# Filler matmuls on TensorE ahead of the first two layer-0 accumulations, written to spare columns of a PSUM tensor

A Trainium2 kernel in raw Bass, reviewed for correctness before it was run.

## The reference

~~~python
import numpy as np
import jax
import jax.numpy as jnp
def _softmax(x, axis=-1):
    return jax.nn.softmax(x, axis=axis)
def _gelu(x):
    return jax.nn.gelu(x, approximate=True)
def _silu(x):
    return jax.nn.silu(x)
def _sigmoid(x):
    return jax.nn.sigmoid(x)
def _layernorm(x, axis=-1, eps=1e-05):
    m = jnp.mean(x, axis=axis, keepdims=True)
    v = jnp.var(x, axis=axis, keepdims=True)
    return (x - m) / jnp.sqrt(v + eps)
def _scatter_add(tgt, idx, src, axis=0):
    return tgt.at[idx].add(src)
def _segment_sum(src, seg, n):
    return jax.ops.segment_sum(src, seg, n)
kernel_name = 'mk_dlrm_tower_d1_rec_r8_8037b9'
def setup_inputs(seed: int=0):
    np.random.seed(seed)
    _w = jnp.asarray
    def _rec_inputs():
        import jax
        import jax.numpy as jnp
        _tk = jax.random.key(seed)
        dense_ctx = jax.random.normal(jax.random.fold_in(_tk, 190), (512, 16), jnp.float32)
        ids = jnp.stack([jax.random.randint(jax.random.fold_in(_tk, 200 + f), (512,), 0, v, jnp.int32) for f, v in enumerate([12500, 1000, 1250, 1250, 12500, 1000, 12500, 1250, 125000, 1250, 1250, 12500, 1250, 12500, 1250, 125000, 125000, 125000, 1250, 12500, 12500, 12500, 125000, 12500, 1000, 12500, 1250, 1000, 12500, 1250, 1250, 12500, 1250, 12500, 125000, 1000, 1250, 12500, 1250, 1250])], axis=1)
        tbl_0 = 0.05 * jax.random.normal(jax.random.fold_in(_tk, 500 + 0), (12500, 32), jnp.float32)
        tbl_1 = 0.05 * jax.random.normal(jax.random.fold_in(_tk, 500 + 1), (1000, 32), jnp.float32)
        tbl_2 = 0.05 * jax.random.normal(jax.random.fold_in(_tk, 500 + 2), (1250, 32), jnp.float32)
        tbl_3 = 0.05 * jax.random.normal(jax.random.fold_in(_tk, 500 + 3), (1250, 32), jnp.float32)
        tbl_4 = 0.05 * jax.random.normal(jax.random.fold_in(_tk, 500 + 4), (12500, 32), jnp.float32)
        tbl_5 = 0.05 * jax.random.normal(jax.random.fold_in(_tk, 500 + 5), (1000, 32), jnp.float32)
        tbl_6 = 0.05 * jax.random.normal(jax.random.fold_in(_tk, 500 + 6), (12500, 32), jnp.float32)
        tbl_7 = 0.05 * jax.random.normal(jax.random.fold_in(_tk, 500 + 7), (1250, 32), jnp.float32)
        tbl_8 = 0.05 * jax.random.normal(jax.random.fold_in(_tk, 500 + 8), (125000, 32), jnp.float32)
        tbl_9 = 0.05 * jax.random.normal(jax.random.fold_in(_tk, 500 + 9), (1250, 32), jnp.float32)
        tbl_10 = 0.05 * jax.random.normal(jax.random.fold_in(_tk, 500 + 10), (1250, 32), jnp.float32)
        tbl_11 = 0.05 * jax.random.normal(jax.random.fold_in(_tk, 500 + 11), (12500, 32), jnp.float32)
        tbl_12 = 0.05 * jax.random.normal(jax.random.fold_in(_tk, 500 + 12), (1250, 32), jnp.float32)
        tbl_13 = 0.05 * jax.random.normal(jax.random.fold_in(_tk, 500 + 13), (12500, 32), jnp.float32)
        tbl_14 = 0.05 * jax.random.normal(jax.random.fold_in(_tk, 500 + 14), (1250, 32), jnp.float32)
        tbl_15 = 0.05 * jax.random.normal(jax.random.fold_in(_tk, 500 + 15), (125000, 32), jnp.float32)
        tbl_16 = 0.05 * jax.random.normal(jax.random.fold_in(_tk, 500 + 16), (125000, 32), jnp.float32)
        tbl_17 = 0.05 * jax.random.normal(jax.random.fold_in(_tk, 500 + 17), (125000, 32), jnp.float32)
        tbl_18 = 0.05 * jax.random.normal(jax.random.fold_in(_tk, 500 + 18), (1250, 32), jnp.float32)
        tbl_19 = 0.05 * jax.random.normal(jax.random.fold_in(_tk, 500 + 19), (12500, 32), jnp.float32)
        tbl_20 = 0.05 * jax.random.normal(jax.random.fold_in(_tk, 500 + 20), (12500, 32), jnp.float32)
        tbl_21 = 0.05 * jax.random.normal(jax.random.fold_in(_tk, 500 + 21), (12500, 32), jnp.float32)
        tbl_22 = 0.05 * jax.random.normal(jax.random.fold_in(_tk, 500 + 22), (125000, 32), jnp.float32)
        tbl_23 = 0.05 * jax.random.normal(jax.random.fold_in(_tk, 500 + 23), (12500, 32), jnp.float32)
        tbl_24 = 0.05 * jax.random.normal(jax.random.fold_in(_tk, 500 + 24), (1000, 32), jnp.float32)
        tbl_25 = 0.05 * jax.random.normal(jax.random.fold_in(_tk, 500 + 25), (12500, 32), jnp.float32)
        tbl_26 = 0.05 * jax.random.normal(jax.random.fold_in(_tk, 500 + 26), (1250, 32), jnp.float32)
        tbl_27 = 0.05 * jax.random.normal(jax.random.fold_in(_tk, 500 + 27), (1000, 32), jnp.float32)
        tbl_28 = 0.05 * jax.random.normal(jax.random.fold_in(_tk, 500 + 28), (12500, 32), jnp.float32)
        tbl_29 = 0.05 * jax.random.normal(jax.random.fold_in(_tk, 500 + 29), (1250, 32), jnp.float32)
        tbl_30 = 0.05 * jax.random.normal(jax.random.fold_in(_tk, 500 + 30), (1250, 32), jnp.float32)
        tbl_31 = 0.05 * jax.random.normal(jax.random.fold_in(_tk, 500 + 31), (12500, 32), jnp.float32)
        tbl_32 = 0.05 * jax.random.normal(jax.random.fold_in(_tk, 500 + 32), (1250, 32), jnp.float32)
        tbl_33 = 0.05 * jax.random.normal(jax.random.fold_in(_tk, 500 + 33), (12500, 32), jnp.float32)
        tbl_34 = 0.05 * jax.random.normal(jax.random.fold_in(_tk, 500 + 34), (125000, 32), jnp.float32)
        tbl_35 = 0.05 * jax.random.normal(jax.random.fold_in(_tk, 500 + 35), (1000, 32), jnp.float32)
        tbl_36 = 0.05 * jax.random.normal(jax.random.fold_in(_tk, 500 + 36), (1250, 32), jnp.float32)
        tbl_37 = 0.05 * jax.random.normal(jax.random.fold_in(_tk, 500 + 37), (12500, 32), jnp.float32)
        tbl_38 = 0.05 * jax.random.normal(jax.random.fold_in(_tk, 500 + 38), (1250, 32), jnp.float32)
        tbl_39 = 0.05 * jax.random.normal(jax.random.fold_in(_tk, 500 + 39), (1250, 32), jnp.float32)
        _rk = jax.random.fold_in(_tk, 7)
        W_top1 = 0.049029 * jax.random.normal(jax.random.fold_in(_tk, 801), (416, 512), jnp.float32)
        W_top2 = 0.0441942 * jax.random.normal(jax.random.fold_in(_tk, 802), (512, 256), jnp.float32)
        W_top3 = 0.0625 * jax.random.normal(jax.random.fold_in(_tk, 803), (256, 1), jnp.float32)
        b_top1 = jnp.zeros((512,), jnp.float32)
        b_top2 = jnp.zeros((256,), jnp.float32)
        return (dense_ctx, ids, tbl_0, tbl_1, tbl_2, tbl_3, tbl_4, tbl_5, tbl_6, tbl_7, tbl_8, tbl_9, tbl_10, tbl_11, tbl_12, tbl_13, tbl_14, tbl_15, tbl_16, tbl_17, tbl_18, tbl_19, tbl_20, tbl_21, tbl_22, tbl_23, tbl_24, tbl_25, tbl_26, tbl_27, tbl_28, tbl_29, tbl_30, tbl_31, tbl_32, tbl_33, tbl_34, tbl_35, tbl_36, tbl_37, tbl_38, tbl_39, W_top1, b_top1, W_top2, b_top2, W_top3)
    dense_ctx, ids, tbl_0, tbl_1, tbl_2, tbl_3, tbl_4, tbl_5, tbl_6, tbl_7, tbl_8, tbl_9, tbl_10, tbl_11, tbl_12, tbl_13, tbl_14, tbl_15, tbl_16, tbl_17, tbl_18, tbl_19, tbl_20, tbl_21, tbl_22, tbl_23, tbl_24, tbl_25, tbl_26, tbl_27, tbl_28, tbl_29, tbl_30, tbl_31, tbl_32, tbl_33, tbl_34, tbl_35, tbl_36, tbl_37, tbl_38, tbl_39, W_top1, b_top1, W_top2, b_top2, W_top3 = _rec_inputs()
    def _L0_rec_setup():
        import jax, jax.numpy as jnp
        import numpy as np
        LAYER_SIZES = [200, 200, 200]
        key = jax.random.key(seed)
        ks = jax.random.split(key, 7)
        B, F, D = (256, 40, 32)
        field_nums = [F, 100, 100]
        inp = {'inputs': jax.random.normal(ks[0], (B, F, D), dtype=jnp.float32)}
        for i, size in enumerate(LAYER_SIZES):
            fan_in = field_nums[i] * F
            inp[f'W{i}'] = jax.random.normal(ks[1 + 2 * i], (size, fan_in), dtype=jnp.float32) * (1.0 / np.sqrt(fan_in))
            inp[f'b{i}'] = jnp.zeros((size,), dtype=jnp.float32)
        return inp
    _L0_rec_all = _L0_rec_setup()
    _L0_rec_in = {k: v for k, v in _L0_rec_all.items() if k in ('W0', 'b0', 'W1', 'b1', 'W2', 'b2')}
    del _L0_rec_all
    return {'dense_ctx': dense_ctx, 'ids': ids, 'tbl_0': tbl_0, 'tbl_1': tbl_1, 'tbl_2': tbl_2, 'tbl_3': tbl_3, 'tbl_4': tbl_4, 'tbl_5': tbl_5, 'tbl_6': tbl_6, 'tbl_7': tbl_7, 'tbl_8': tbl_8, 'tbl_9': tbl_9, 'tbl_10': tbl_10, 'tbl_11': tbl_11, 'tbl_12': tbl_12, 'tbl_13': tbl_13, 'tbl_14': tbl_14, 'tbl_15': tbl_15, 'tbl_16': tbl_16, 'tbl_17': tbl_17, 'tbl_18': tbl_18, 'tbl_19': tbl_19, 'tbl_20': tbl_20, 'tbl_21': tbl_21, 'tbl_22': tbl_22, 'tbl_23': tbl_23, 'tbl_24': tbl_24, 'tbl_25': tbl_25, 'tbl_26': tbl_26, 'tbl_27': tbl_27, 'tbl_28': tbl_28, 'tbl_29': tbl_29, 'tbl_30': tbl_30, 'tbl_31': tbl_31, 'tbl_32': tbl_32, 'tbl_33': tbl_33, 'tbl_34': tbl_34, 'tbl_35': tbl_35, 'tbl_36': tbl_36, 'tbl_37': tbl_37, 'tbl_38': tbl_38, 'tbl_39': tbl_39, 'W_top1': W_top1, 'b_top1': b_top1, 'W_top2': W_top2, 'b_top2': b_top2, 'W_top3': W_top3, 'L0_rec_W0': _L0_rec_in['W0'], 'L0_rec_b0': _L0_rec_in['b0'], 'L0_rec_W1': _L0_rec_in['W1'], 'L0_rec_b1': _L0_rec_in['b1'], 'L0_rec_W2': _L0_rec_in['W2'], 'L0_rec_b2': _L0_rec_in['b2']}
def reference(dense_ctx, ids, tbl_0, tbl_1, tbl_2, tbl_3, tbl_4, tbl_5, tbl_6, tbl_7, tbl_8, tbl_9, tbl_10, tbl_11, tbl_12, tbl_13, tbl_14, tbl_15, tbl_16, tbl_17, tbl_18, tbl_19, tbl_20, tbl_21, tbl_22, tbl_23, tbl_24, tbl_25, tbl_26, tbl_27, tbl_28, tbl_29, tbl_30, tbl_31, tbl_32, tbl_33, tbl_34, tbl_35, tbl_36, tbl_37, tbl_38, tbl_39, W_top1, b_top1, W_top2, b_top2, W_top3, L0_rec_W0, L0_rec_b0, L0_rec_W1, L0_rec_b1, L0_rec_W2, L0_rec_b2):
    import jax
    import jax.numpy as jnp
    def _L0_rec_ref(inputs, W0, b0, W1, b1, W2, b2):
        import jax, jax.numpy as jnp
        import numpy as np
        LAYER_SIZES = [200, 200, 200]
        params = [(W0, b0), (W1, b1), (W2, b2)]
        B, F, D = inputs.shape
        h = inputs
        outs = []
        n_layers = len(params)
        for i, (W, bias) in enumerate(params):
            x = jnp.einsum('bhd,bmd->bhmd', h, inputs).reshape(B, -1, D)
            y = jax.nn.relu(jnp.einsum('oi,bid->bod', W, x) + bias[None, :, None])
            if i != n_layers - 1:
                h, direct = jnp.split(y, 2, axis=1)
            else:
                direct = y
            outs.append(direct)
        result = jnp.concatenate(outs, axis=1)
        return result.sum(-1)
    e = jnp.stack([tbl_0[ids[:, 0]], tbl_1[ids[:, 1]], tbl_2[ids[:, 2]], tbl_3[ids[:, 3]], tbl_4[ids[:, 4]], tbl_5[ids[:, 5]], tbl_6[ids[:, 6]], tbl_7[ids[:, 7]], tbl_8[ids[:, 8]], tbl_9[ids[:, 9]], tbl_10[ids[:, 10]], tbl_11[ids[:, 11]], tbl_12[ids[:, 12]], tbl_13[ids[:, 13]], tbl_14[ids[:, 14]], tbl_15[ids[:, 15]], tbl_16[ids[:, 16]], tbl_17[ids[:, 17]], tbl_18[ids[:, 18]], tbl_19[ids[:, 19]], tbl_20[ids[:, 20]], tbl_21[ids[:, 21]], tbl_22[ids[:, 22]], tbl_23[ids[:, 23]], tbl_24[ids[:, 24]], tbl_25[ids[:, 25]], tbl_26[ids[:, 26]], tbl_27[ids[:, 27]], tbl_28[ids[:, 28]], tbl_29[ids[:, 29]], tbl_30[ids[:, 30]], tbl_31[ids[:, 31]], tbl_32[ids[:, 32]], tbl_33[ids[:, 33]], tbl_34[ids[:, 34]], tbl_35[ids[:, 35]], tbl_36[ids[:, 36]], tbl_37[ids[:, 37]], tbl_38[ids[:, 38]], tbl_39[ids[:, 39]]], axis=1)
    z = _L0_rec_ref(e, L0_rec_W0, L0_rec_b0, L0_rec_W1, L0_rec_b1, L0_rec_W2, L0_rec_b2)
    z = z.reshape(z.shape[0], -1)
    h = jnp.concatenate([z, dense_ctx], axis=1)
    h = jnp.maximum(h @ W_top1 + b_top1, 0.0)
    h = jnp.maximum(h @ W_top2 + b_top2, 0.0)
    y = h @ W_top3
    return y
_drawn_inputs = setup_inputs
def setup_inputs(seed=0):
    import zlib
    import numpy as np
    out = dict(_drawn_inputs(seed))
    spreads = {'b_top1': (0.0, 2.0),
     'b_top2': (0.0, 2.0),
     'L0_rec_b0': (0.0, 0.302),
     'L0_rec_b1': (0.0, 0.588),
     'L0_rec_b2': (0.0, 0.8)}
    factors = {'tbl_0': 8.0,
     'tbl_1': 8.0,
     'tbl_2': 8.0,
     'tbl_3': 8.0,
     'tbl_4': 8.0,
     'tbl_5': 8.0,
     'tbl_6': 8.0,
     'tbl_7': 8.0,
     'tbl_8': 8.0,
     'tbl_9': 8.0,
     'tbl_10': 8.0,
     'tbl_11': 8.0,
     'tbl_12': 8.0,
     'tbl_13': 8.0,
     'tbl_14': 8.0,
     'tbl_15': 8.0,
     'tbl_16': 8.0,
     'tbl_17': 8.0,
     'tbl_18': 8.0,
     'tbl_19': 8.0,
     'tbl_20': 8.0,
     'tbl_21': 8.0,
     'tbl_22': 8.0,
     'tbl_23': 8.0,
     'tbl_24': 8.0,
     'tbl_25': 8.0,
     'tbl_26': 8.0,
     'tbl_27': 8.0,
     'tbl_28': 8.0,
     'tbl_29': 8.0,
     'tbl_30': 8.0,
     'tbl_31': 8.0,
     'tbl_32': 8.0,
     'tbl_33': 8.0,
     'tbl_34': 8.0,
     'tbl_35': 8.0,
     'tbl_36': 8.0,
     'tbl_37': 8.0,
     'tbl_38': 8.0,
     'tbl_39': 8.0,
     'L0_rec_W0': 8.0,
     'L0_rec_W1': 8.0,
     'L0_rec_W2': 6.346,
     'dense_ctx': 8.0}
    for name, (base, spread) in spreads.items():
        noise = np.random.default_rng([zlib.crc32(name.encode()), seed]).standard_normal(out[name].shape)
        drawn = base * np.exp(spread * noise) if base else spread * noise
        out[name] = jnp.asarray(drawn.astype(out[name].dtype))
    for name, factor in factors.items():
        out[name] = (out[name] * factor).astype(out[name].dtype)
    return out
~~~

## The kernel before

This version passed the check below.

Parts that the change does not touch are left out, as marked.

~~~python
from collections import namedtuple
from contextlib import ExitStack
import numpy as np
import concourse.bass as bass
from concourse import mybir
F32 = mybir.dt.float32
F32R = mybir.dt.float32r
I32 = mybir.dt.int32
ALU = mybir.AluOpType
ACT = mybir.ActivationFunctionType
FIELDS = 40
DIM = 32
LAYER = 200
HALF = LAYER // 2
DENSE = 16
TOP1, TOP2 = 512, 256
COLS = 256
BLOCK = COLS // DIM
CG = COLS // 128
DIM_HALF = DIM // CG
FLD_PART = 128 // (CG * BLOCK)
FLD_DMA = FIELDS // FLD_PART
SHIFTS = 3
TILES0 = (FIELDS // 2 + 1) // SHIFTS
PAIRS0 = SHIFTS * FIELDS
REPEATED = -(-(SHIFTS * TILES0 - 1) // FLD_PART)
ROWS_X = FIELDS + REPEATED * FLD_PART
HID_IN, FLD_IN = 25, 5
HID_OUT, FLD_OUT = HALF // HID_IN, FIELDS // FLD_IN
HID_MAIN = HID_IN - 1
MAIN = HID_MAIN * FLD_IN
PAIRS = HID_IN * FLD_IN
TILES = HID_OUT * FLD_OUT
GROUP = 4
FLD_HALVES = FLD_OUT // GROUP
GROUPS = TILES // GROUP
GROUPS0 = 2
TILE_BASE = (0, TILES0, TILES0 + TILES)
ALL_TILES = TILES0 + 2 * TILES
OPERAND_ROWS = (PAIRS0 + 1, PAIRS + 1, PAIRS + 1)
PRODUCT_RING, HEADS_RING = 6, 4
RING = 12
PREP_TILES = 5
EARLY_LOADS, AHEAD_LOADS = 5, 3
FIRST = 4
Q_PARTS = 4
Place = namedtuple("Place", "group ring slot parity")
def cin_kernel(nc, ids, table, w0a, w0b, w1, w2, dense_t, wt1z, wt1d, wt2, wt3, bt1, bt2,
               ident_in, sum16_in, ones_in, out):
    blocks = ids.shape[1] - 1
    batch = blocks * BLOCK
    duos = blocks // 2
    assert blocks >= 6
    last_groups = GROUPS0 + 2 * GROUPS
    def place(layer, block, odd=None):
        if odd is None:
            i = block + layer
            group = slot = 0
            for k in range(i):
                for lay, n in ((0, GROUPS0), (1, GROUPS), (2, GROUPS)):
                    if 0 <= k - lay < blocks:
                        group, slot = group + n, slot + 1
            for lay, n in ((0, GROUPS0), (1, GROUPS))[:layer]:
                if 0 <= i - lay < blocks:
                    group, slot = group + n, slot + 1
            return Place(group, group % RING, slot, slot % 2)
        at = place(layer, 4 + odd)
        return Place(block * last_groups + (at.group - (4 + odd) * last_groups), at.ring,
                     block * 3 + (at.slot - (4 + odd) * 3), at.parity)
    total_groups = blocks * last_groups
    total_slots = blocks * 3
    ctx = ExitStack()
    with ctx:
        def sb(name, shape, dt=F32):
            return ctx.enter_context(nc.sbuf_tensor(name, shape, dt))
        def ps(name, shape, dt=F32):
            return ctx.enter_context(nc.psum_tensor(name, shape, dt))
        def sem(name):
            return ctx.enter_context(nc.semaphore(name))
        x_rows = nc.dram_tensor("x_rows", [duos, 2 * ROWS_X, COLS], F32, kind="Internal").ap()
        with nc.sbuf_tensor("raw_weights", [128, ALL_TILES, 2 * LAYER], F32) as raw_weights:
            pass
        weights = sb("weights", [128, ALL_TILES, 2 * LAYER], F32R)
        x_pairs = sb("x_pairs", [128, 1 + TILES0, COLS])
        x_rep = sb("x_rep", [128, 2, FLD_OUT, COLS])
        hid_rep = [sb(f"hid_rep{n}", [128, HID_OUT, COLS]) for n in (1, 2)]
        with nc.sbuf_tensor("product", [128, PRODUCT_RING, GROUP, COLS], F32) as product:
            pass
        tails = sb("tails", [128, PRODUCT_RING, GROUP, COLS], F32R)
        heads = sb("heads", [128, HEADS_RING, GROUP, COLS], F32R)
        acc_copy = sb("acc_copy", [128, CG, 2 * LAYER])
        y_relu = sb("y_relu", [128, 2, CG, LAYER])
        y_fold = sb("y_fold", [128, 2, LAYER])
        hid = [sb(f"hid{n}", [HALF, COLS]) for n in (1, 2)]
        z_t = sb("z_t", [HALF + DENSE, Q_PARTS, batch])
        gathered = sb("gathered", [128, FIRST, FLD_DMA, DIM_HALF])
        rows_all = sb("rows_all", [128, blocks + 1, FLD_DMA], I32)
        marker = sb("marker", [1, blocks])
        ident = sb("ident", [128, 128])
        sum16 = sb("sum16", [128, BLOCK])
        wt3_sb = sb("wt3_sb", [128, TOP2 // 128])
        bt1_sb = sb("bt1_sb", [128, TOP1 // 128])
        bt2_sb = sb("bt2_sb", [128, TOP2 // 128])
        wt1z_sb = x_pairs[0:HALF + DENSE, :, :].rearrange("p a c -> p (a c)").rearrange(
            "p (q n) -> p q n", q=Q_PARTS)
        wt2_sb = hid_rep[0][:, :, :]
        top1_act = product[:, :, :, :].rearrange("p a b c -> p (a b c)")[:, 0:TOP1 // 128 * batch].rearrange(
            "p (t n) -> p t n", t=TOP1 // 128)
        top2_act = hid_rep[1][:, :, :].rearrange("p a c -> p (a c)")[:, 0:TOP2 // 128 * batch].rearrange(
            "p (t n) -> p t n", t=TOP2 // 128)
        y_row = acc_copy[0:1, :, :].rearrange("p a c -> p (a c)")[:, 0:batch]
        acc = ps("acc", [128, 2, CG, 512])
        hid_ps = ps("hid_ps", [128, 2, 512])
        z_ps = ps("z_ps", [128, 2, 512])
        ids_loaded = sem("ids_loaded")
        consts_loaded = sem("consts_loaded")
        swapped_loaded = [sem(f"swapped_loaded{n}") for n in range(2)]
        prep_added = sem("prep_added")
        weight_heads = sem("weight_heads")
        weight_tails = sem("weight_tails")
        ones_loaded = sem("ones_loaded")
        hid_ones_loaded = sem("hid_ones_loaded")
        rows_ready = sem("rows_ready")
        x_gathered = sem("x_gathered")
        first_gathered = [sem(f"first_gathered{b}") for b in range(FIRST)]
        x_stored = sem("x_stored")
        first_stored = [sem(f"first_stored{b}") for b in range(FIRST)]
        blocks_stored = sem("blocks_stored")
        pairs_loaded = sem("pairs_loaded")
        x_rep_loaded = [[sem(f"x_rep_loaded{p}{h}") for h in range(FLD_HALVES)] for p in range(2)]
        hid_loaded = [[sem(f"hid_loaded{n}{half}") for half in range(2)] for n in (1, 2)]
        products_made = sem("products_made")
        heads_made = sem("heads_made")
        tails_made = sem("tails_made")
        groups_used = sem("groups_used")
        acc_copied = sem("acc_copied")
        y_summed = sem("y_summed")
        halves_summed = sem("halves_summed")
        y_relued = sem("y_relued")
        y_folded = sem("y_folded")
        y_turned = sem("y_turned")
        z_copied = sem("z_copied")
        hid_copied = [sem("hid_copied1"), sem("hid_copied2")]
        top_loaded = sem("top_loaded")
        top2_loaded = sem("top2_loaded")
        top1_done = sem("top1_done")
        top1_relued = sem("top1_relued")
        top2_done = sem("top2_done")
        top2_relued = sem("top2_relued")
        y_done = sem("y_done")
        y_copied = sem("y_copied")
        out_stored = sem("out_stored")
        PAIR_DMAS = 1 + SHIFTS
        X_REP_DMAS = 1 + GROUP
        HID_PART = HID_OUT // 2
        CONSTS = 6
        GATHERS, STORES = 16 * FLD_DMA, 16 * 2
        prep = [(0, GROUP, w0a[:, 0:GROUP, :]), (GROUP, TILES0 - GROUP, w0a[:, GROUP:TILES0, :])]
        for layer, w in ((1, w1), (2, w2)):
            for t in range(0, TILES, PREP_TILES):
                k = min(PREP_TILES, TILES - t)
                prep.append((TILE_BASE[layer] + t, k, w[:, t:t + k, :]))
        split_until = [2, 2 + -(-TILES // PREP_TILES), len(prep)]
        prep_loaded = [sem(f"prep_loaded{n}") for n in range(len(prep))]
        def split_after(i, layer=None, q=None):
            w1 = list(range(split_until[0], split_until[1]))
            w2 = list(range(split_until[1], split_until[2]))
            if i == "start":
                return list(range(split_until[0])) + w1[:3]
            if (i, layer) == (0, 0):
                return w1[3:4]
            if (i, layer) == (1, 1):
                return w1[4 + q // 2:5 + q // 2] + (w2[q // 2 - 2:q // 2 - 1] if q >= GROUPS // 2 else [])
            if (i, layer) == (2, 1):
                return w2[2 + q // 2:] if q == GROUPS - 2 else w2[2 + q // 2:3 + q // 2]
            return []
        def raw(n):
            t, k, _ = prep[n]
            return raw_weights[:, t:t + k, LAYER:2 * LAYER]
        def swapped(n):
            t, k, _ = prep[n]
            flat = hid_rep[n][:, :, :].rearrange("p a c -> p (a c)")
            return flat[:, 0:k * LAYER].rearrange("p (t o) -> p t o", o=LAYER)
        def slots_of(i, odd):
            slots = [(layer, where(layer, i, odd), i - layer) for layer in range(3)]
            if odd is None:
                before = [(layer, where(layer, i - 1, None), i - 1 - layer) for layer in range(3)]
                before = ([x for x in before if x[1]] or [None])[-1]
            else:
                at = slots[0][1]
                before = (2, Place(at.group - GROUPS, (at.ring - GROUPS) % RING, at.slot - 1, 1 - at.parity), i - 3)
# ... lines 192 to 204 left out
        def where(layer, i, odd):
            if odd is None:
                return place(layer, i - layer) if 0 <= i - layer < blocks else None
            return place(layer, i - layer, (odd + layer) % 2)
# ... lines 209 to 229 left out
        def pairs_parts(duo, parity):
            parts = [(x_pairs[0:PAIRS0, 0, :],
                      block_rows(duo, parity, 0, FIELDS).unsqueeze(1).to_broadcast([FIELDS, SHIFTS, COLS]))]
            for j in range(SHIFTS):
                rows = block_rows(duo, parity, j, FIELDS)
                parts.append((x_pairs[j:PAIRS0:SHIFTS, 1:1 + TILES0, :],
                              bass.AP(tensor=rows.tensor, offset=rows.offset,
                                      ap=[[COLS, FIELDS], [SHIFTS * COLS, TILES0], [1, COLS]])))
            return parts
        @block.sync
        def _(sp):
            def load_pairs(duo, parity):
                for part in pairs_parts(duo, parity):
                    sp.dma_start(*part).then_inc(pairs_loaded, 16)
            sp.dma_start(rows_all[:, :, :], ids).then_inc(ids_loaded, 16)
            for n in range(2):
                t, k, _ = prep[n]
                sp.dma_start(swapped(n), w0b[:, t:t + k, :]).then_inc(swapped_loaded[n], 16)
            for dst, src in ((ident[:, :], ident_in), (sum16[:, :], sum16_in), (z_t[HALF:HALF + DENSE, 0, :], dense_t),
                             (wt3_sb[:, :], wt3), (bt1_sb[:, :], bt1), (bt2_sb[:, :], bt2)):
                sp.dma_start(dst, src).then_inc(consts_loaded, 16)
# ... lines 251 to 253 left out
            def load_x_rep(duo, parity, half):
# ... lines 255 to 259 left out
                rows = block_rows(duo, parity, half * GROUP * FLD_IN, FIELDS // FLD_HALVES)
                by_field = bass.AP(tensor=rows.tensor, offset=rows.offset,
                                   ap=[[COLS, FLD_IN], [FLD_IN * COLS, GROUP], [1, COLS]])
                sp.dma_start(x_rep[MAIN:PAIRS, parity, groups, :], by_field).then_inc(x_rep_loaded[parity][half], 16)
# ... lines 264 to 267 left out
            for part in pairs_parts(0, 0)[2:]:
                sp.dma_start(*part).then_inc(pairs_loaded, 16)
            sp.wait_ge(pairs_loaded, 16 * PAIR_DMAS)
            load_x_rep(0, 0, 0)
            sp.wait_ge(prep_added, 2)
# ... lines 273 to 279 left out
            def step(i, odd, duo=None):
                l0, l1, l2 = (where(layer, i, odd) for layer in range(3))
                whole = odd is not None
                parity = odd if whole else i % 2
                duo = duo if whole else i // 2
# ... lines 285 to 294 left out
                if not whole and i == 0:
                    load_x_rep(0, 0, 1)
                if not whole and 0 < i < blocks and l2 is None:
                    for half in range(FLD_HALVES):
                        load_x_rep(duo, parity, half)
                if whole or i < blocks:
                    if not whole:
                        sp.wait_ge(hid_copied[0], i + 1)
                    if l1 is not None:
                        sp.wait_ge(products_made, l1.group + GROUPS)
                    load_hid(0, (0, 2, 3) if not whole and i == 0 else range(HID_OUT))
                    for half in range(FLD_HALVES) if l2 is not None else ():
                        sp.wait_ge(products_made, l2.group + (half + 1) * HID_OUT)
                        load_x_rep(duo, parity, half)
                if l1 is not None:
                    sp.wait_ge(hid_copied[1], i)
                    if l2 is not None:
                        sp.wait_ge(products_made, l2.group + GROUPS)
                    load_hid(1)
# ... lines 314 to 368 left out
        def _(act):
# ... lines 370 to 391 left out
            for part in pairs_parts(0, 0)[:2]:
                act.dma_start(*part).then_inc(pairs_loaded, 16)
            act.wait_ge(first_gathered[1], GATHERS)
            for part in stored_parts(1, 1):
                act.dma_start(*part).then_inc(first_stored[1], 16)
            act.wait_ge(pairs_loaded, 16 * PAIR_DMAS)
            load_weights(split_until[0] + 4)
            def make_heads(layer, at, b, q):
# ... lines 400 to 417 left out
            def copy_turned(layer, at, b):
                act.wait_ge(y_turned, at.slot + 1)
                cols = slice(b * BLOCK, (b + 1) * BLOCK) if isinstance(b, int) else bass.ds(b * BLOCK, BLOCK)
                if layer < 2:
                    for half in range(2):
                        above_zero(act, hid_loaded[layer][half], b * (32 * HID_PART))
                    act.activation(hid[layer][:, :], hid_ps[0:HALF, layer, 0:COLS], ACT.Copy).then_inc(hid_copied[layer], 1)
                    act.activation(z_t[0:HALF, layer, cols], z_ps[0:HALF, at.parity, 0:BLOCK], ACT.Copy).then_inc(z_copied, 1)
                else:
                    act.activation(z_t[0:HALF, 2:4, cols],
                                   z_ps[0:HALF, at.parity, 0:2 * BLOCK].rearrange("p (q b) -> p q b", q=2),
                                   ACT.Copy).then_inc(z_copied, 1)
            def last_heads_and_results(slot, previous):
# ... lines 431 to 448 left out
            def step(i, odd):
# ... lines 450 to 467 left out
                elif l0:
                    make_heads(*l0, 0)
                    make_heads(*l0, 1)
                    if odd is None and i == 0:
                        load_weights(split_until[1])
                    split_heads(*(split_after(i, 0, 0) if odd is None else ()))
                def split_now(q):
                    return split_after(i, 1, q) if odd is None and l1 else ()
                split_heads(*split_now(0))
                for q in range(2) if first else ():
                    make_heads(*first, q)
                if odd is None and i == 1:
                    load_weights(split_until[1] + AHEAD_LOADS)
                if before:
# ... lines 482 to 530 left out
            act.wait_ge(y_done, 1)
            act.activation(y_row, z_ps[0:1, 0, 0:batch], ACT.Copy).then_inc(y_copied, 1)
        @block.vector
        def _(dve):
            dve.wait_ge(ids_loaded, 16)
            dve.tensor_tensor(rows_all[:, 0:blocks, :], rows_all[:, 0:blocks, :],
                              rows_all[:, blocks:blocks + 1, :].to_broadcast([128, blocks, FLD_DMA]), ALU.add).then_inc(rows_ready, 1)
            def split_tails(*chunks_now):
                for n in chunks_now:
                    t, k, _ = prep[n]
                    dve.wait_ge(weight_heads, n + 1)
                    dve.tensor_tensor(weights[:, t:t + k, LAYER:2 * LAYER], raw(n),
                                      weights[:, t:t + k, 0:LAYER].bitcast(F32), ALU.subtract).then_inc(weight_tails, 1)
            for n in range(2):
                dve.wait_ge(prep_loaded[n], 16)
                dve.wait_ge(swapped_loaded[n], 16)
                dve.tensor_tensor(raw(n), raw(n), swapped(n), ALU.add).then_inc(prep_added, 1)
            split_tails(*split_after("start"))
            def make_products(layer, at, q, b, parity):
                g, place0 = at.group + q, (at.ring + q) % PRODUCT_RING
                rows = OPERAND_ROWS[layer]
                out = product[0:rows, place0:place0 + 2, :, :]
                if layer == 0:
                    dve.wait_ge(pairs_loaded, (b + 1) * (16 * PAIR_DMAS))
                    first = x_pairs[0:rows, 0, :].unsqueeze(1).to_broadcast([rows, TILES0, COLS])
                    second = x_pairs[0:rows, 1:1 + TILES0, :]
                    out = out.rearrange("p a b c -> p (a b) c")[:, 0:TILES0, :]
                else:
                    half, hid_block = q // HID_OUT, q % HID_OUT
                    if q < HID_OUT:
                        dve.wait_ge(hid_loaded[layer - 1][hid_block // HID_PART], (b + 1) * (32 * HID_PART))
                    if q == 0 and isinstance(b, int) and b == 0:
                        dve.wait_ge(hid_ones_loaded, 16 * 2)
                    if hid_block == 0 and layer == 1:
                        if isinstance(b, int):
                            dve.wait_ge(x_rep_loaded[parity][half], (b // 2 + 1) * (16 * X_REP_DMAS))
                        else:
                            dve.wait_ge(x_rep_loaded[parity][half], (b - parity + 2) * (8 * X_REP_DMAS))
                    shape = [rows, 2, GROUP, COLS]
                    first = hid_rep[layer - 1][0:rows, hid_block:hid_block + 2, :].unsqueeze(2).to_broadcast(shape)
                    second = x_rep[0:rows, parity, half * GROUP:(half + 1) * GROUP, :].unsqueeze(1).to_broadcast(shape)
                above_zero(dve, groups_used, g - (PRODUCT_RING - 2))
                if q == 0 and isinstance(b, int) and b == 0:
                    tiles = ((0, GROUP), (GROUP, TILES0)) if layer == 0 else ((0, 1), (1, 2))
                    for a, z in tiles:
                        dve.tensor_tensor(out[:, a:z], first[:, a:z], second[:, a:z], ALU.mult).then_inc(products_made, 1)
                    return
                dve.tensor_tensor(out, first, second, ALU.mult).then_inc(products_made, 2)
            def make_tails(layer, q, g, ring):
                tiles, rows = group_tiles(layer, q), OPERAND_ROWS[layer]
                dve.wait_ge(heads_made, g + 1)
                dve.tensor_tensor(tails[0:rows, ring % PRODUCT_RING, 0:tiles, :],
                                  product[0:rows, ring % PRODUCT_RING, 0:tiles, :],
                                  heads[0:rows, ring % HEADS_RING, 0:tiles, :].bitcast(F32),
                                  ALU.subtract).then_inc(tails_made, 1)
            previous = [None]
            def sum_halves(layer, at, b):
                dve.wait_ge(acc_copied, at.slot + 1)
                dve.tensor_tensor(acc_copy[:, :, 0:LAYER], acc_copy[:, :, 0:LAYER], acc_copy[:, :, LAYER:2 * LAYER],
                                  ALU.add).then_inc(halves_summed, 1)
            def fold(layer, at, b):
                first = HALF if layer < 2 else 0
                dve.wait_ge(y_relued, at.slot + 1)
                above_zero(dve, y_turned, at.slot - 1)
                dve.tensor_tensor(y_fold[:, at.parity, first:LAYER], y_relu[:, at.parity, 0, first:LAYER],
                                  y_relu[:, at.parity, 1, first:LAYER],
                                  ALU.add).then_inc(y_folded, 1)
            def make_previous_tails(g, ring, between=None):
                layer, q = previous[0]
                make_tails(layer, q, g - 2, (ring - 2) % RING)
                if between:
                    fold(*between)
                make_tails(layer, q + 1, g - 1, (ring - 1) % RING)
                previous[0] = None
            def step(i, odd):
                before, l0, l1, l2 = slots_of(i, odd)
                first, second = (l1, l2) if l1 else (l2, None)
                for layer in range(3):
                    at = where(layer, i, odd)
                    if at is None:
                        continue
                    parity = (i - layer) % 2 if odd is None else (odd + layer) % 2
                    for q in range(0, (GROUPS, GROUPS0)[layer == 0], 2):
                        last_turn = odd is None and i == blocks and layer == 2
                        if last_turn and q == 4:
                            sum_halves(*first)
                        make_products(layer, at, q, i - layer, parity)
                        if last_turn and q == 4:
                            fold(*first)
                        between = None
                        if first and layer == first[0] and q == 4 and before and before[0] > 0:
                            between = before
                        if second and layer == second[0] and q == 6 and not last_turn:
                            between = first
                        if previous[0]:
                            make_previous_tails(at.group + q, at.ring + q, between)
                            if l0 and first and layer == first[0] and q == 6:
                                fold(*l0)
                        previous[0] = (layer, q)
                        if odd is None and (i == 0 or i == 1 and (layer, q) in ((0, 0), (1, 0))):
                            make_previous_tails(at.group + 2, at.ring + 2)
                        if odd is None:
                            split_tails(*split_after(i, layer, q))
                if odd is None and i == 0:
                    sum_halves(*l0)
                    fold(*l0)
            dve.wait_ge(ones_loaded, 16 * 2)
            iterations(dve, step)
            make_previous_tails(total_groups, total_groups)
            sum_halves(2, place(2, blocks - 1), blocks - 1)
            fold(2, place(2, blocks - 1), blocks - 1)
        @block.tensor
        def _(pe):
            pe.wait_ge(consts_loaded, 16 * CONSTS)
            def accumulate(layer, at, b, q):
                g, ring = at.group + q, (at.ring + q) % RING
                rows, last_q = OPERAND_ROWS[layer], (GROUPS, GROUPS0)[layer == 0] - 1
                if isinstance(b, int) and b == 0:
                    pe.wait_ge(weight_tails, split_until[0] + q - 1 if layer == 0 else
                               split_until[layer - 1] + (GROUP * q + GROUP - 1) // PREP_TILES + 1)
                if q == 0:
                    above_zero(pe, acc_copied, at.slot - 1)
                pe.wait_ge(tails_made, g + 1)
                tiles = group_tiles(layer, q)
                for k in range(tiles):
                    w = weights[0:rows, TILE_BASE[layer] + GROUP * q + k, :]
                    for c in range(CG):
                        nc.tensor.matmul(acc[:, at.parity, c, 0:2 * LAYER], dims(heads[0:rows, ring % HEADS_RING, k, :], c), w,
                                         start=(q == 0 and k == 0), stop=False)
                        last = nc.tensor.matmul(acc[:, at.parity, c, LAYER:2 * LAYER], dims(tails[0:rows, ring % PRODUCT_RING, k, :], c),
                                                w[:, 0:LAYER], start=False, stop=(q == last_q and k == tiles - 1))
                last.then_inc(groups_used, 1)
            def turn(layer, at, b):
                pe.wait_ge(y_relued, at.slot + 1)
                above_zero(pe, z_copied, at.slot - 1)
                if layer < 2:
                    above_zero(pe, hid_copied[layer], b)
                    for c in range(CG):
                        nc.tensor.transpose(dims(hid_ps[0:HALF, layer, 0:COLS], c), y_relu[:, at.parity, c, 0:HALF],
                                            ident[:, :])
                pe.wait_ge(y_folded, at.slot + 1)
                for n, first in enumerate((HALF,) if layer < 2 else (0, HALF)):
                    last = nc.tensor.matmul(z_ps[0:HALF, at.parity, n * BLOCK:(n + 1) * BLOCK],
                                            y_fold[:, at.parity, first:first + HALF], sum16[:, :], start=True, stop=True)
                last.then_inc(y_turned, 1)
            def step(i, odd):
                before, l0, l1, l2 = slots_of(i, odd)
                first, second = (l1, l2) if l1 else (l2, None)
                if before and before[0] == 0:
                    turn(*before)
                    before = None
                if l0:
                    accumulate(*l0, 0)
                    accumulate(*l0, 1)
                if l0 and first:
                    accumulate(*first, 0)
                    accumulate(*first, 1)
                if l0 and before and before[0] < 2:
                    turn(*before)
                    before = None
                for q in (range(2, 5) if l0 else range(4)) if first else ():
                    accumulate(*first, q)
                if before and not l0:
                    turn(*before)
                if l0 and before:
                    turn(*before)
                if l0 and first:
                    turn(*l0)
                for q in range(5 if l0 else 4, GROUPS) if first else ():
                    accumulate(*first, q)
                if second:
                    turn_at = 4 if l0 else 2
                    for q in range(turn_at):
                        accumulate(*second, q)
                    turn(*first)
                    for q in range(turn_at, GROUPS):
                        accumulate(*second, q)
            iterations(pe, step)
            def top1(t, parts, end=False):
                bank, cols = acc[:, t // CG, t % CG, 0:batch], slice(t * 128, (t + 1) * 128)
                for q in parts:
                    rows = HALF + DENSE if q == 0 else HALF
                    last = nc.tensor.matmul(bank, wt1z_sb[0:rows, q, cols], z_t[0:rows, q, :],
                                            start=(q == 0), stop=(q == Q_PARTS - 1))
                if end:
                    last.then_inc(top1_done, 1)
            last_slot = place(2, blocks - 1)
            assert last_slot.parity == 1
            pe.wait_ge(top_loaded, 16 * 2)
            pe.wait_ge(acc_copied, total_slots - 1)
            pe.wait_ge(z_copied, total_slots - 1)
            for t in range(CG):
                top1(t, (0, 1))
            turn(2, last_slot, blocks - 1)
            pe.wait_ge(acc_copied, total_slots)
            for t in range(CG, 2 * CG):
                top1(t, (0, 1))
            pe.wait_ge(z_copied, total_slots)
            for t in range(2 * CG):
                top1(t, (2, 3), end=True)
            pe.wait_ge(top2_loaded, 16)
            for k in range(TOP1 // 128):
                pe.wait_ge(top1_relued, k + 1)
                for t in range(TOP2 // 128):
                    last = nc.tensor.matmul(hid_ps[:, t, 0:batch], wt2_sb[:, k, t * 128:(t + 1) * 128], top1_act[:, k, :],
                                            start=(k == 0), stop=(k == TOP1 // 128 - 1))
                    if k == TOP1 // 128 - 1:
                        last.then_inc(top2_done, 1)
            for k in range(TOP2 // 128):
                pe.wait_ge(top2_relued, k + 1)
                last = nc.tensor.matmul(z_ps[0:1, 0, 0:batch], wt3_sb[:, k:k + 1], top2_act[:, k, :],
                                        start=(k == 0), stop=(k == TOP2 // 128 - 1))
            last.then_inc(y_done, 1)
def lay_out(inputs):
    def arr(name):
        return np.asarray(inputs[name])
    shift = np.arange(SHIFTS)[:, None, None] + SHIFTS * np.arange(TILES0)[None, None, :]
    i = np.arange(FIELDS)[None, :, None]
    i, m = np.broadcast_arrays(i, (i + shift) % FIELDS)
    w = arr("L0_rec_W0").reshape(LAYER, FIELDS, FIELDS)
    w0a = np.zeros((128, TILES0, LAYER), w.dtype)
    w0b = np.zeros((128, TILES0, LAYER), w.dtype)
    w0a[:PAIRS0] = w[:, i, m].transpose(2, 1, 3, 0).reshape(PAIRS0, TILES0, LAYER)
    w0a[PAIRS0, 0] = arr("L0_rec_b0")
    w0b[:PAIRS0] = w[:, m, i].transpose(2, 1, 3, 0).reshape(PAIRS0, TILES0, LAYER)
    w0b[0:PAIRS0:SHIFTS, 0] = 0
    w0b[SHIFTS - 1:PAIRS0:SHIFTS, TILES0 - 1] = 0
    batch = arr("ids").shape[0]
    ids = arr("ids").reshape(batch // BLOCK, BLOCK, FLD_DMA, FLD_PART).transpose(3, 1, 0, 2)
    ids = np.broadcast_to(ids[:, None], (FLD_PART, CG) + ids.shape[1:]).reshape(128, batch // BLOCK, FLD_DMA)
    packed = {"w0a": w0a, "w0b": w0b}
    for n in (1, 2):
        w = arr(f"L0_rec_W{n}").reshape(LAYER, HID_OUT, HID_IN, FLD_HALVES, GROUP, FLD_IN)
        full = np.zeros((128, TILES, LAYER), w.dtype)
        full[:PAIRS] = w.transpose(2, 5, 3, 1, 4, 0).reshape(PAIRS, TILES, LAYER)
        full[PAIRS, 0] = arr(f"L0_rec_b{n}")
        packed[f"w{n}"] = full
    wt1 = arr("W_top1")
    packed["dense_t"] = np.ascontiguousarray(arr("dense_ctx").T)
    packed["wt1z"] = np.ascontiguousarray(wt1[:2 * LAYER].reshape(Q_PARTS, HALF, TOP1).transpose(1, 0, 2))
    packed["wt1d"] = np.ascontiguousarray(wt1[2 * LAYER:])
    packed["wt2"] = np.ascontiguousarray(arr("W_top2").reshape(TOP1 // 128, 128, TOP2).transpose(1, 0, 2))
    packed["wt3"] = np.ascontiguousarray(arr("W_top3").reshape(TOP2 // 128, 128).T)
    packed["bt1"] = np.ascontiguousarray(arr("b_top1").reshape(TOP1 // 128, 128).T)
    packed["bt2"] = np.ascontiguousarray(arr("b_top2").reshape(TOP2 // 128, 128).T)
    packed["ident"] = np.eye(128, dtype=np.float32)
    packed["sum16"] = np.repeat(np.eye(BLOCK, dtype=np.float32), DIM_HALF, axis=0)
    tables = [arr(f"tbl_{f}") for f in range(FIELDS)]
    table = np.concatenate(tables)
    packed["table"] = np.concatenate([table[:, c * DIM_HALF:(c + 1) * DIM_HALF] for c in range(CG)])
    firsts = np.cumsum([0] + [t.shape[0] for t in tables[:-1]]).astype(np.int32)
    firsts = firsts.reshape(FLD_DMA, FLD_PART).T[:, None, None, :]
    firsts = firsts + (len(table) * np.arange(CG, dtype=np.int32))[None, :, None, None]
    firsts = np.broadcast_to(firsts, (FLD_PART, CG, BLOCK, FLD_DMA)).reshape(128, FLD_DMA)
    packed["ids"] = np.ascontiguousarray(np.concatenate([ids, firsts[:, None, :].astype(ids.dtype)], axis=1))
    packed["ones"] = np.ones((1, 2 * FLD_OUT * COLS), np.float32)
    return packed
def build(nc, packed, batch):
    def dram(name):
        a = packed[name]
        return nc.dram_tensor(f"in_{name}", a.shape, mybir.dt.from_np(a.dtype), kind="ExternalInput").ap()
    args = {name: dram(name) for name in packed}
    out = nc.dram_tensor("out_y", (batch, 1), F32, kind="ExternalOutput").ap()
    cin_kernel(nc, args["ids"], args["table"], args["w0a"], args["w0b"], args["w1"],
               args["w2"], args["dense_t"], args["wt1z"], args["wt1d"], args["wt2"], args["wt3"], args["bt1"],
               args["bt2"], args["ident"], args["sum16"], args["ones"], out)
def kernel(**inputs):
    import concourse.bacc as bacc
    from concourse.bass_utils import run_bass_kernel_spmd
    packed = lay_out(inputs)
    nc = bacc.Bacc("TRN2", target_bir_lowering=False, num_devices=1)
    build(nc, packed, packed["dense_t"].shape[1])
    r = run_bass_kernel_spmd(nc, [{f"in_{name}": a for name, a in packed.items()}], core_ids=[0])
    return r.results[0]["out_y"]
~~~

## The change

At the start of the kernel the TensorE queue idles while VectorE and ScalarE prepare the products, heads and tails of the first blocks, so the array clock is throttled when real work arrives. The change adds `keep_busy(b)`, which waits until block `b`'s pair rows are in SBUF and then issues `BUSY = 9` identity matmuls. Their results, which nobody reads, go to columns 128 to 255 of `z_ps`, which the block results do not use. It runs only in the first two prologue steps, so the steady loop is unchanged.

~~~diff
--- before.py
+++ after.py
@@ -42,8 +42,9 @@
 RING = 12
 PREP_TILES = 5
 EARLY_LOADS, AHEAD_LOADS = 5, 3
 FIRST = 4
+BUSY = 9
 Q_PARTS = 4
 Place = namedtuple("Place", "group ring slot parity")
 def cin_kernel(nc, ids, table, w0a, w0b, w1, w2, dense_t, wt1z, wt1d, wt2, wt3, bt1, bt2,
                ident_in, sum16_in, ones_in, out):
@@ -672,14 +673,20 @@
                 for n, first in enumerate((HALF,) if layer < 2 else (0, HALF)):
                     last = nc.tensor.matmul(z_ps[0:HALF, at.parity, n * BLOCK:(n + 1) * BLOCK],
                                             y_fold[:, at.parity, first:first + HALF], sum16[:, :], start=True, stop=True)
                 last.then_inc(y_turned, 1)
+            def keep_busy(b):
+                pe.wait_ge(pairs_loaded, (b + 1) * 16 * PAIR_DMAS)
+                for _ in range(BUSY):
+                    nc.tensor.matmul(z_ps[:, 0, 128:256], ident[:, :], ident[:, :], start=True, stop=True)
             def step(i, odd):
                 before, l0, l1, l2 = slots_of(i, odd)
                 first, second = (l1, l2) if l1 else (l2, None)
                 if before and before[0] == 0:
                     turn(*before)
                     before = None
+                if odd is None and i < 2:
+                    keep_busy(i)
                 if l0:
                     accumulate(*l0, 0)
                     accumulate(*l0, 1)
                 if l0 and first:
~~~

## The check

The check is the build for the chip, then a run in the instruction-level simulator with its race detector on. The run must end, and the outputs must be finite and agree with the reference within bounds. The ways it can end:

A. it passes
B. a data race: two accesses to the same memory (SBUF, PSUM or DRAM) that nothing orders, a PSUM bank conflict among them
C. a semaphore race: a wait that different increments can meet, or an increment or clear that is not ordered with a wait and can change what the wait sees
D. deadlock or hang: instructions wait on each other for ever, whether the build finds the cycle, the simulator stops, or the run times out
E. NaN or inf turns up in an output or on the way
F. wrong values: finite, but they differ from the reference by more than the check allows
G. a read of memory that was never written or still holds another tile's data, or an access out of bounds
H. the build refuses the kernel: no space, an operand or instruction that the hardware rules do not allow, or a check of the builder such as low-precision accumulation
I. the chip stops the program with an error

## The review, before the run

The change touches `z_ps` (written), `ident` (read) and `pairs_loaded` (one more waiter).

**`z_ps` bank 0, step i = 1: the place that deserves the least trust.** `z_ps` is `[128, 2, 512]` in float32. Each parity index is therefore exactly one 2 KiB bank. `place(0, 0)` has slot 0 and parity 0.

In step 1, `before` is layer 0 of block 0, so TensorE first runs `turn(*before)`. That writes `z_ps[0:HALF, 0, 0:BLOCK]` and raises `y_turned` to 1. The next TensorE code is `keep_busy(1)`, nine writes to `z_ps[:, 0, 128:256]`. Those are other columns of the same bank, over all four quadrants.

Meanwhile ScalarE, released by `act.wait_ge(y_turned, at.slot + 1)`, copies `hid_ps` to `hid[0]`. It then reads `z_ps[0:HALF, at.parity, 0:BLOCK]`, which is bank 0, partitions 0 to 99, and increments `z_copied`.

TensorE has no wait on `z_copied` between the turn and the filler. Inside the turn, `above_zero(pe, z_copied, at.slot - 1)` is vacuous for slot 0. The only new wait is `pe.wait_ge(pairs_loaded, (b + 1) * 16 * PAIR_DMAS)`, which is 128. The eight DMAs behind it load `x_pairs`. What they need is block 1's stored rows and block 0's layer-0 products to be done with `x_pairs`. The SP lines that issue them are partly left out, but nothing in their data needs ScalarE's z copy.

The overlap is also likely in time. Block 1's pairs can load while block 0 still goes through matmul, accumulator copy, halves sum, relu and fold. The wait may already be met when the turn ends. Nine float32 matmuls then run while ScalarE does a 256-column copy and the z read.

The Trainium skill's PSUM page says that a TensorE write and a ScalarE read in one bank and quadrant collide even at disjoint columns. The rest of this kernel respects that: `z_ps` and `acc` alternate banks by slot parity, and each reuse waits for the copy two slots back. The filler is the exception. Bank 1 would have been free here, since slot 1 is turned only later.

**Step i = 0.** No earlier slot has used `z_ps`, so `keep_busy(0)` has the bank to itself.

**Written bits.** Each filler has `start=True` and clears the bits of bank 0, but not its data. Every z matmul is a single `start=True, stop=True` group. The layer-2 turn already puts two such groups in one bank before a read. No partial sum is lost. The final `z_ps[0:1, 0, 0:batch]` group covers columns 128 to 255, but starts fresh on the same engine.

**Deadlock.** Layer-0 accumulation of block `b` needs tails, which need products. `make_products` already waits for the same `(b + 1) * 16 * PAIR_DMAS`. At i = 1 the turn that releases `hid_copied[0]` comes before the new wait. No cycle appears.

**Semaphore counts.** `PAIR_DMAS` is 4, so the thresholds are 64 and 128. Block 2's loads must follow block 1's products, which themselves wait for 128. Later increments cannot stand in for missing ones.

**Operands.** `ident` is fully loaded under `pe.wait_ge(consts_loaded, 16 * CONSTS)`. The matmul is 128 by 128 by 128 in float32, and 128 output columns fit one bank. Nothing is unwritten or out of bounds. `odd is None and i < 2` keeps `b` a Python integer.

**Numerics.** No reader consumes the fillers' results, so values would stay right if the collision were not modelled. That is the main route to a pass: a detector that compares only bytes would see columns 0:8 against 128:256 and stay silent.

Chances: A 23%, B 69%, C 2%, D 2%, E 0.5%, F 1%, G 1%, H 1%, I 0.5%.

Forecast: B

## The result

The version failed with a data race.

~~~text
PsumBankConflict: PSUM bank conflict (core 0): PE WRITE(z_ps) and the earlier Activation READ(z_ps) both use PSUM bank 6, partitions 0-31, and nothing orders them: the earlier instruction is Activation instruction #25 and engine PE is only synchronized with Activation instructions through #23. Two engines may not access one 2048-byte PSUM bank within the same 32-partition quadrant at the same time, reads included and whether or not their bytes overlap (here partitions 0-99 on Activation and 0-127 on PE): the bank is one single-ported RAM per partition and the hardware does not arbitrate. On trn2 the NEFF runs to completion and NRT reports TRAINIUM_NC_ERROR_TYPE_PSUM_COLLISION (NRT_EXEC_COMPLETED_WITH_ERR, code 1004), a colliding read can return corrupted data and a colliding Activation or DVE write is mostly dropped; measured for every pairing of a PE write, an Activation read or write and a DVE read or write in one block, clean across quadrants and across banks. Order the two with a semaphore wait, or put them on different banks. (neuron-cc's scheduler fences such pairs, in a pass concourse does not run; Tile serializes the accesses to each PSUM bank.)
Prior Instruction I-2181 : ACT Activation out=[dt.float32@z_t_set:[[2048, 100], [1, 8]]] in=[dt.float32@z_ps_set:[[1024, 100], [1, 8]], 0, 1, 0] func=ActivationFunctionType.Copy  update:S[z_copied]++1
Current Instruction I-3608 :  PE Matmult wait:S[pairs_loaded]>=128 out=[dt.float32@z_ps_set+128:[[1024, 128], [1, 128]]] in=[dt.float32@ident_set:[[128, 128], [1, 128]], dt.float32@ident_set:[[128, 128], [1, 128]]] start_tensor_calc=True stop_tensor_calc=True tile_size=(128, 128) tile_position=(0, 0) 
~~~

## The repair

A later version passed the same check. Against the failing version:

~~~diff
--- before.py
+++ after.py
@@ -671,19 +671,19 @@
                                             ident[:, :])
                 pe.wait_ge(y_folded, at.slot + 1)
                 for n, first in enumerate((HALF,) if layer < 2 else (0, HALF)):
                     last = nc.tensor.matmul(z_ps[0:HALF, at.parity, n * BLOCK:(n + 1) * BLOCK],
                                             y_fold[:, at.parity, first:first + HALF], sum16[:, :], start=True, stop=True)
                 last.then_inc(y_turned, 1)
             def keep_busy(b):
                 pe.wait_ge(pairs_loaded, (b + 1) * 16 * PAIR_DMAS)
                 for _ in range(BUSY):
-                    nc.tensor.matmul(z_ps[:, 0, 128:256], ident[:, :], ident[:, :], start=True, stop=True)
+                    nc.tensor.matmul(hid_ps[:, 1, 0:128], ident[:, :], ident[:, :], start=True, stop=True)
             def step(i, odd):
                 before, l0, l1, l2 = slots_of(i, odd)
                 first, second = (l1, l2) if l1 else (l2, None)
                 if before and before[0] == 0:
                     turn(*before)
                     before = None
                 if odd is None and i < 2:
                     keep_busy(i)
                 if l0:
~~~

## Why

**The fault.** `z_ps` is `[128, 2, 512]` in float32, so each parity index is one 2 KiB bank. `acc` is declared first and fills four banks, and `hid_ps` fills two. If tensors are placed in declaration order, `z_ps[:, 0, :]` is the seventh, which is the PSUM bank 6 of the message.

The filler is `nc.tensor.matmul(z_ps[:, 0, 128:256], ident[:, :], ident[:, :], start=True, stop=True)`. Its columns are spare, but its bank is the one that even-parity slots use for their z results.

**Order of events on TensorE.**
- In step 0, `keep_busy(0)` runs before any turn. Nobody else has used the bank.
- In step 1, `before` is layer 0 of block 0, slot 0, parity 0. `turn(*before)` writes `z_ps[0:HALF, 0, 0:BLOCK]` and fires `last.then_inc(y_turned, 1)`.
- `keep_busy(1)` follows at once. Its only wait is `(1 + 1) * 16 * 4 = 128` on `pairs_loaded`.

**On ScalarE,** `y_turned` releases `copy_turned`. It copies `hid_ps` to `hid[0]`, then reads `z_ps[0:HALF, at.parity, 0:BLOCK]` and increments `z_copied`. TensorE has no wait on that increment before the filler. The `above_zero(pe, z_copied, at.slot - 1)` in the turn asks nothing for slot 0.

The tool names exactly this pair. The Activation reads 100 partitions by 8 columns at offset 0 of `z_ps`, writes offset 0 of `z_t` (layer 0, block 0), and updates `z_copied`. The Matmult carries `wait:S[pairs_loaded]>=128`, which identifies `keep_busy(1)`. TensorE is synchronized through Activation #23 and the read is #25. Disjoint columns do not help, because the rule is per bank and 32-partition quadrant.

**The repair.** One line changes: the filler now writes `hid_ps[:, 1, 0:128]`. That index is the layer-1 bank, since the turn writes `hid_ps[0:HALF, layer, 0:COLS]`.

Layer 1 of block 0 is accumulated in step 1. It is turned only as `before` of step 2, after both fillers in TensorE's program order. `copy_turned` on ScalarE reads that bank only after the turn's `y_turned`. At the time of either filler, then, no other engine has an access to it in the code printed. The turns' later accesses are ordered behind the fillers by the TensorE queue and `y_turned`, and the final `hid_ps[:, t, 0:batch]` matmuls come later on the same queue. This takes the filler off the bank that ScalarE reads without order, so it is a cure and does not merely quiet the check. The repaired version passed.

The index matters. `hid_ps[:, 0, ...]` would meet ScalarE's copy of `hid_ps[0:HALF, 0, 0:COLS]` after the same turn (not run). `z_ps[:, 1, 128:256]` looks equally free, because slot 1 is turned only after the filler in step 1 (not run). A wait on `z_copied` before the filler should also order the pair, but would shorten the time the filler is meant to cover (not run).

**Not changed by the repair.** `BUSY`, the `pairs_loaded` wait, the `i < 2` gate and the `ident` operands are the same in the failing and passing versions.

**Not settled.** Nothing shown gives the times at which the two accesses would run on a chip, or whether the filler gains any speed.

## On a chip

The Trainium skill's PSUM page says that a TensorE write and a ScalarE read overlapping in one bank and quadrant raise `PSUM_COLLISION`, even at disjoint columns, and that the colliding read mostly gets wrong data. Here an overlap could corrupt the layer-0 z values of block 0 and would end the run with status 1004. Whether the two overlap in a given run depends on timing that nothing shown measures.

## The review in hindsight

The review found the fault and chose the right letter. The deciding step was to go from columns to banks and then look for a wait: "TensorE has no wait on `z_copied` between the turn and the filler." It named the same pair as the tool, with the same threshold of 128, and noticed that `above_zero(pe, z_copied, at.slot - 1)` is vacuous for slot 0. It also cleared step 0, where the same line is harmless.

One passage did less than it seemed to. The argument that "the overlap is also likely in time" is an estimate that rests partly on lines left out above. The verdict did not need it, since the message speaks only of missing order. The main doubt, that a detector might compare bytes only, was marked as such and did not change the choice.

## What to carry to other kernels

When an instruction is added whose result nobody reads, check the PSUM bank it lands in, not only its columns. List every other engine that reads or writes that bank and quadrant, and find the semaphore wait that orders each one against the new write. Do this for every trip on which the code runs: here the same line was harmless on the first trip and unordered on the second. Before calling a bank free, check that every earlier access by another engine is ordered before the new write, that every later one is ordered behind it (here by a wait on the increment of a later matmul of the same queue), and that no accumulation group is still open there, since a `start=True` matmul clears the bank's written bits in the quadrants it writes.
